# A change to a kernel

A Trainium2 kernel in raw Bass. Each change is traced through the code before it is run; then its result is given, and at the end why.

## The inputs

From the reference program:

~~~python
kernel_name = 'mk_conv_seq_d2_conv_nhwc768_r4_295d19'
~~~

The reference program's inputs, by name, type and shape:

~~~text
x: float32 [1, 48, 48, 192]
L0_conv_qkv_w: float32 [192, 576]
L0_conv_qkv_b: float32 [576]
L0_conv_proj_w: float32 [192, 192]
L0_conv_proj_b: float32 [192]
L0_conv_rel_pos_h: float32 [95, 16]
L0_conv_rel_pos_w: float32 [95, 16]
L0_conv_ln1_g: float32 [192]
L0_conv_ln1_b: float32 [192]
L0_conv_ln2_g: float32 [192]
L0_conv_ln2_b: float32 [192]
L0_conv_mlp_w1: float32 [192, 768]
L0_conv_mlp_b1: float32 [768]
L0_conv_mlp_w2: float32 [768, 192]
L0_conv_mlp_b2: float32 [192]
L1_conv_g1: float32 [192]
L1_conv_be1: float32 [192]
L1_conv_g2: float32 [192]
L1_conv_be2: float32 [192]
L1_conv_w1: float32 [8, 24, 24, 2]
L1_conv_b1: float32 [8, 24, 2]
L1_conv_w2: float32 [8, 24, 24, 2]
L1_conv_b2: float32 [8, 24, 2]
L1_conv_fc1_w: float32 [192, 768]
L1_conv_fc1_b: float32 [768]
L1_conv_fc2_w: float32 [768, 192]
L1_conv_fc2_b: float32 [192]
~~~

## The kernel

This version passes the check below. Parts that the changes do not touch are left out, as marked.

~~~python
from contextlib import ExitStack
import concourse.bass as bass
from concourse import mybir
F32 = mybir.dt.float32
F16 = mybir.dt.float16
ALU = mybir.AluOpType
ACT = mybir.ActivationFunctionType
AX = mybir.AxisListType.X
ds = bass.ds
S = 48
N = S * S
C = 192
C2 = C // 2
NH = 12
HD = C // NH
SCALE = HD ** -0.5
T = 96
NT = N // T
CT = 4
NC = NT // CT
CW = CT * T
HID = 4 * C
HM = HID // 128
KT = N // 128
QW = 2 * CW
NQ = N // QW
STEPS = NQ * KT
GS = STEPS // NQ
MP = 5
MW = 464
# ... lines 31 to 37 stand in the diff
R3 = S // 3
NV = 9
QR = 3 * HD + 4 * R3
# ... lines 41 to 55 left out
def wait_used(eng, sem, count):
    if not (isinstance(count, int) and count <= 0):
        eng.wait_ge(sem, count)
def norm_chunk(dve, nc, src, stats, mv, rstd, dst, sem, n, dst_free, beside_root=lambda: None):
    dve.nop(nofuse=True)
    for t in range(CT):
        ins = nc.vector.bn_stats(stats[:, t, :], src[:, t, :])
# ... lines 63 to 66 left out
        ins = nc.vector.bn_aggr(mv[:, t, :], stats[:, t, :])
    ins.then_inc(sem["mean"], 1)
    dve.wait_ge(sem["mean"], n + 1)
    nc.vector.tensor_scalar(rstd[:, 0, :], mv[:, :, 1], EPS, None, ALU.add).then_inc(sem["var"], 1)
    beside_root()
    dve.wait_ge(sem["rstd"], n + 1)
    dst_free()
    for t in range(CT):
        ins = nc.vector.tensor_scalar(dst[:, t, :], src[:, t, :], mv[:, t, 0:1], rstd[:, 1, t:t + 1],
                                      ALU.subtract, ALU.mult)
    ins.then_inc(sem["out"], 1)
def norm_root(pool, nc, rstd, sem, n):
    pool.wait_ge(sem["var"], n + 1)
    nc.gpsimd.tensor_tensor(rstd[:, 1, :], rstd[:, 0, :], rstd[:, 2, :], ALU.pow).then_inc(sem["rstd"], 1)
def build(nc, d, out):
    ctx = ExitStack()
    with ctx:
        def sb(name, shape, dt=F32, where=ctx):
            return where.enter_context(nc.sbuf_tensor(name, shape, dt))
        def sem(name):
            return ctx.enter_context(nc.semaphore(name))
# ... lines 88 to 94 stand in the diff
        attn = sb("attn", [T, NT, C])
        v_all = sb("v_all", [128, NH, KT, HD])
        w_qkv = sb("w_qkv", [C2 + 1, 2, 3 * C])
        w_proj = sb("w_proj", [C2, 2, C])
        w_up = [sb("w_up0", [C2, 2, 2, HID], F16)]
        w_dn = [sb("w_dn0", [128, 2, HM, C], F16)]
        b_up = [sb(f"b_up{i}", [128, HM]) for i in range(2)]
        gain = [sb(f"gain{i}", [C2, 2]) for i in range(3)]
# ... lines 103 to 109 stand in the diff
        dft_h = sb("dft_h", [2 * S, 2, 2 * S])
        f_w = sb("f_w", [C2, 2, 2, 2, C2])
# ... lines 112 to 114 left out
        xin = sb("xin", [T, CT, C])
        xh2 = [sb(f"xh{i}", [T, CT, C]) for i in range(2)]
# ... lines 117 to 137 stand in the diff
            r3 = sb("r3", [T, NT, C], F32, r)
        qc, kc = (sb(n, [128, 2, N], F16) for n in ("qc", "kc"))
# ... lines 140 to 147 stand in the diff
            o_sb = sb("o_sb", [128, 2, CW], F32, r)
            w_up_f = [sb(f"w_up_f{i}", [C2, 2, HID], F32, r) for i in range(2)]
            w_dn_f = [sb(f"w_dn_f{i}", [128, HM, C], F32, r) for i in range(2)]
        with ExitStack() as r:
            hid_f = sb("hid_f", [128, HM, CW], F32, r)
# ... lines 153 to 170 left out
        ps = ctx.enter_context(nc.psum_tensor("ps", [128, 8, 512], F32))
        first_in = sem("first_in")
# ... lines 173 to 179 left out
        x_hi = sem("x_hi")
        x_lo = sem("x_lo")
# ... lines 182 to 189 stand in the diff
        ln1 = norm_sems("ln1")
        t1_ps = sem("t1_ps")
        xnt_ok = sem("xnt_ok")
        kq_ps = sem("kq_ps")
        kq_hi = sem("kq_hi")
        kq_lo = sem("kq_lo")
# ... lines 196 to 205 stand in the diff
        k_in = [sem("k_in0"), sem("k_in1")]
        qv_in = [sem("qv_in0"), sem("qv_in1")]
        wk_ok = sem("wk_ok")
        rel_pair = sem("rel_pair")
# ... lines 210 to 231 left out
        up0 = {k: sem(f"mlp0_{k}") for k in ("up_ps", "act", "hi", "lo", "dn_ps", "sum")}
        up1 = {k: sem(f"mlp1_{k}") for k in ("up_ps", "act", "hi", "lo", "dn_ps", "sum")}
# ... lines 234 to 260 left out
        y_out = sem("y_out")
        block = ctx.enter_context(nc.Block())
# ... lines 263 to 269 stand in the diff
        def load_consts(eng):
            load(eng, w_proj[:, :, :], d["L0_conv_proj_w"].rearrange("(k p) n -> p k n", p=C2))
            for i, bu in enumerate(("L0_conv_mlp_b1", "L1_conv_fc1_b")):
# ... lines 273 to 277 left out
            for i, nm in enumerate(("L0_conv_proj_b", "L0_conv_mlp_b2", "L1_conv_g1", "L1_conv_be1", "L1_conv_fc2_b")):
                load(eng, rows[:, i, :], d[nm].rearrange("(o c) -> o c", o=1).to_broadcast([T, C]))
# ... lines 280 to 284 left out
            for r in range(2):
                load(eng, f_b2[r * S:(r + 1) * S, :], d["f_b2"][r:r + 1, :].to_broadcast([S, C]))
# ... lines 287 to 292 left out
        def wait_consts(eng):
            eng.wait_ge(consts, ALL_CONSTS)
# ... lines 295 to 300 stand in the diff
                k = x // 6 * 5 + x % 6 + LEAD
                if x % 6 < 5:
                    if not (last and k // GU >= NQ - 1):
                        at[x].append(("max", k // GU + 1, k % GU))
                elif k % GU == GROUP_K and not (last and k // GU >= NQ):
                    at[x].append(("mt", k // GU, 0))
            for q in range(NQ):
                if not (first and q == 0):
                    at[2 * q * GS + 11].append(("out", q - 1, 0))
# ... lines 310 to 318 left out
        before = [("max", 0, k) for k in range(GU)] + [("max", 1, k) for k in range(LEAD)]
# ... lines 320 to 328 left out
        def ring_slot(n, p, u):
            if is_at(n, NH - 1) and flat(n)[u][:2] == ("out", 1):
# ... lines 331 to 333 left out
            return (p * STEPS + s) % 4
        RING = 3
# ... lines 336 to 352 stand in the diff
            first(w_qkv[0:C2, :, :], d["L0_conv_qkv_w"].rearrange("(k p) n -> p k n", p=C2))
            first(w_qkv[C2:C2 + 1, 1, :], d["L0_conv_qkv_b"])
# ... lines 355 to 361 stand in the diff
                if c + 3 < NC:
                    load_x(c + 3)
                sp.wait_ge(kq_lo, c * 4 + 4)
# ... lines 365 to 382 stand in the diff
                for r, part in enumerate((0, 0, 1)):
                    sp.dma_start(ka[r * HD:(r + 1) * HD, p, :],
# ... lines 385 to 402 stand in the diff
                b = (p + q) % 2
                sp.wait_ge(unit_ok, count)
                sp.dma_start(m_d[b].rearrange("(k t) -> k t", t=128), mneg[:, :]).then_inc(m_out, 16)
                sp.wait_ge(m_out, 16 * (n * NQ + q + 1))
                sp.dma_start(qv[QR:QR + 1, b, :, :],
                             m_d[b:b + 1, :].unsqueeze(1).to_broadcast([1, NV, QW])).then_inc(qv_in[b], 16)
            def period(n, p):
                last = is_at(n, NH - 1)
# ... lines 411 to 418 left out
                if not is_at(n, NH - 2):
# ... lines 420 to 422 left out
                m_through_dram(n + 1, 1 - p, 0, units_to(n, "mt", NQ))
# ... lines 424 to 438 stand in the diff
            load_qv(0, 0, 0)
            m_through_dram(0, 0, 0, before.index(("mt", 0, 0)) + 1)
            load_c(1, 1)
            for i, (up, dn) in enumerate((("L0_conv_mlp_w1", "L0_conv_mlp_w2"), ("L1_conv_fc1_w", "L1_conv_fc2_w"))):
# ... lines 443 to 447 left out
            rounds(sp, NH // 2 - 1, two_periods)
            period(NH - 2, 0)
            period(NH - 1, 1)
            def load_xr(c):
                wait_used(sp, xb_ok, c)
                sp.dma_start(xin[:, :, :], x_t[:, ds(c * CT, CT), :]).then_inc(xr_in, 16)
            u1_t = u1_d.rearrange("(t a) r k c -> (a r k) t c", a=2)
            u2_t = u2_d.rearrange("(t a) r k c -> (a r k) t c", a=2)
            def store_u1(c):
                sp.wait_ge(u_ok, c + 1)
                sp.dma_start(u1_t[:, ds(c * CT, CT), :], u_sb[:, :, :]).then_inc(u_out, 16)
# ... lines 459 to 466 left out
            sp.wait_ge(u_out, 16 * NC)
            def f_load(g):
                for r in range(2):
                    sp.dma_start(f_in[r * S:(r + 1) * S, g % 2, :, :],
                                 u1_d[:, r, ds(g * KG, KG), :]).then_inc(f_in_ok[g % 2], 16)
# ... lines 472 to 484 left out
            def load_u2(c):
                wait_used(sp, iw_ps, c)
                sp.dma_start(u_sb[:, :, :], u2_t[:, ds(c * CT, CT), :]).then_inc(u2_in, 16)
            def store_out(c):
                sp.wait_ge(up1["sum"], c + 1)
                sp.dma_start(out_t[:, ds(c * CT, CT), :], y_sb[:, :, :]).then_inc(y_out, 16)
# ... lines 491 to 497 left out
            store_out(NC - 1)
            sp.wait_ge(y_out, 16 * NC)
        @block.gpsimd
        def _(pool):
            nc.gpsimd.memset(rstd[:, 2, :], -0.5).then_inc(exponent, 1)
# ... lines 503 to 505 left out
                ins = nc.gpsimd.memset(xnt[i][C2:C2 + 1, :, :], 1.0)
# ... lines 507 to 516 stand in the diff
            def copy_v(n, p):
                nc.gpsimd.tensor_copy(v_ext[:, p, :, 0:HD],
                                      v_all[:, ds(n, 1), :, :].rearrange("p o j c -> p (o j) c")).then_inc(v_in, 1)
# ... lines 520 to 522 left out
            for w in w_up_f + w_dn_f:
                nc.gpsimd.tensor_scalar(w[:, :, :], w[:, :, :], WS, None, ALU.mult).then_inc(w_scaled, 1)
            pool.wait_ge(w_scaled, 4)
            for i in range(2):
                for f, hi in ((w_up_f[i], w_up[i][:, :, 0, :]), (w_dn_f[i], w_dn[i][:, 0, :, :])):
                    nc.gpsimd.tensor_copy(hi, f[:, :, :]).then_inc(w_hi, 1)
            pool.wait_ge(w_hi, 4)
            for i in range(2):
                for f, hi, lo in ((w_up_f[i], w_up[i][:, :, 0, :], w_up[i][:, :, 1, :]),
                                  (w_dn_f[i], w_dn[i][:, 0, :, :], w_dn[i][:, 1, :, :])):
                    nc.gpsimd.tensor_tensor(lo, f[:, :, :], hi, ALU.subtract).then_inc(w_pair, 1)
# ... lines 534 to 538 left out
            def lo_of_hidden(c, sems, tiles=range(HM)):
                for m in tiles:
                    pool.wait_ge(sems["hi"], c * HM + m + 1)
                    nc.gpsimd.tensor_tensor(hid[:, m, 1, :], hid_f[:, m, :], hid[:, m, 0, :],
                                            ALU.subtract).then_inc(sems["lo"], 1)
            def residual(c):
                pool.wait_ge(xr_in, 16 * (c + 1))
                wait_used(pool, x1_ok, c)
                nc.gpsimd.tensor_tensor(xb[:, :, :], xin[:, :, :],
                                        rows[:, 0:1, :].to_broadcast([T, CT, C]), ALU.add).then_inc(xb_ok, 1)
            def bias_into(c, row, norm, done):
                pool.wait_ge(norm["out"], c + 1)
                x1_c = x1[:, ds(c * CT, CT), :]
                nc.gpsimd.tensor_tensor(x1_c, x1_c, rows[:, row:row + 1, :].to_broadcast([T, CT, C]),
                                        ALU.add).then_inc(done, 1)
# ... lines 554 to 564 left out
            def skip(c):
                pool.wait_ge(h1_ok, c + 1)
                nc.gpsimd.tensor_tensor(r3[:, ds(c * CT, CT), :], h1[:, :, :], y_sb[:, :, :],
                                        ALU.add).then_inc(r3_ok, 1)
# ... lines 569 to 572 left out
            skip(NC - 1)
            def block1(c, more):
                lo_of_hidden(c, up1, range(POOL_TILES))
                if more:
                    norm_root(pool, nc, rstd, ln4, c + 1)
                    bias_into(c + 1, 4, ln4, x3b_ok)
            norm_root(pool, nc, rstd, ln4, 0)
            bias_into(0, 4, ln4, x3b_ok)
# ... lines 581 to 590 stand in the diff
            def in_key_order(x):
                return x.rearrange("p (j a b) -> p a j b", j=3, b=R3)
            def gain_bias(c):
                act.wait_ge(t1_ps, c + 1)
                wait_used(act, v_ps, c - 1)
                for k in range(2):
                    nc.scalar.activation(xnt[c % 2][0:C2, k, :], ps[0:C2, k, 0:CW], ACT.Identity,
                                         bias=shift[0][:, k:k + 1], scale=gain[0][:, k:k + 1])
                    nc.scalar.activation(in_key_order(xnk[c % 2][0:C2, k, :]),
                                         ps[0:C2, k, 0:CW].rearrange("p (a j b) -> p a j b", j=3, b=R3),
# ... lines 601 to 645 stand in the diff
            def attn_transposed(c, bank=4):
                act.wait_ge(at_ps, c + 1)
                wait_used(act, pr_ps, c)
                nc.scalar.activation(at_t[:, :, :], ps[0:C2, bank:bank + 2, 0:CW], ACT.Copy).then_inc(att_ok, 1)
            def norm_transposed(c, i, ps_sem, done, bank=4):
                act.wait_ge(ps_sem, c + 1)
                wait_used(act, x_lo, c + i * NC)
                for k in range(2):
                    nc.scalar.activation(xnt_f[:, k, :], ps[0:C2, bank + k, 0:CW], ACT.Identity,
                                         bias=shift[1 + i][:, k:k + 1], scale=gain[1 + i][:, k:k + 1])\
                      .then_inc(done, 1)
                act.wait_ge(done, 2 * c + 2)
                nc.scalar.activation(chunk_of(xnt_all, c)[:, :, 0, :], xnt_f[:, :, :], ACT.Copy).then_inc(x_hi, 1)
# ... lines 659 to 678 left out
            def out_group(n, p, q):
                par = (NQ * p + q) % 2
# ... lines 681 to 687 left out
                nc.scalar.activation(o_sb[:, par, :], ps[:, 7, 0:CW], ACT.Copy).then_inc(o_ok, 1)
            wait_consts(act)
            nc.scalar.activation(f_wn[:, :, :], f_w[:, 0, :, 1, :], ACT.Copy, scale=-1.0).then_inc(fw_neg, 1)
# ... lines 691 to 698 left out
            def gelus(c, i, sems, between):
                wait_used(act, sems["lo"], c * HM)
                def hi(m):
                    act.wait_ge(sems["act"], c * HM + m + 1)
                    nc.scalar.activation(hid[:, m, 0, :], hid_f[:, m, :], ACT.Copy).then_inc(sems["hi"], 1)
                for m in range(HM):
# ... lines 705 to 707 left out
                    nc.scalar.activation(hid_f[:, m, :], ps[:, m % 2, 0:CW], ACT.Gelu,
                                         bias=b_up[i][:, m:m + 1], scale=1 / WS).then_inc(sems["act"], 1)
# ... lines 710 to 714 left out
            def spectrum(c):
                act.wait_ge(fw_ps, c + 1)
                wait_used(act, u_out, 16 * c)
                nc.scalar.activation(u_sb[:, :, :].rearrange("p (a b) c -> p a (b c)", a=2),
                                     ps[0:4 * KF, 6:8, 0:2 * C], ACT.Copy).then_inc(u_ok, 1)
# ... lines 720 to 731 left out
            def f_transformed(g):
                act.wait_ge(fh_ps, g + 1)
                wait_used(act, f1_ps, g)
                nc.scalar.activation(f_x[:, :, :, :, :].rearrange("p a k r h -> p a (k r h)"),
                                     ps[0:C2, 0:2, 0:KG * 2 * S], ACT.Copy).then_inc(fx_ok, 1)
            def f_inverse(g):
# ... lines 738 to 741 left out
                nc.scalar.activation(f_u[:, 4, :], ps[0:2 * S, 6, 0:C], ACT.Copy).then_inc(fu_ok, 1)
# ... lines 743 to 765 left out
        def _(pe):
            def mm(o, l, r, start=True, stop=True):
                return nc.tensor.matmul(o, l, r, start=start, stop=stop)
# ... lines 769 to 774 left out
            pe.wait_ge(first_in, FIRST)
            def transpose_chunk(c):
                pe.wait_ge(ln1["out"], c + 1)
# ... lines 778 to 782 left out
            for c in range(NC):
# ... lines 784 to 786 left out
                for i in range(4):
                    wait_used(pe, kq_lo, 4 * (c - 1) + i + 1)
                    col = (C if i < 2 else 0) + (i % 2) * C2
                    xn = (xnk if i < 2 else xnt)[c % 2]
                    mm(ps[0:C2, 2 + i, 0:CW], w_qkv[0:C2, 0, col:col + C2], xn[0:C2, 0, :], stop=False)
                    mm(ps[0:C2, 2 + i, 0:CW], w_qkv[:, 1, col:col + C2], xn[:, 1, :],
# ... lines 793 to 795 left out
                for j in range(3):
                    o = ps[:, 6 + j // 2, (j % 2) * C:(j % 2 + 1) * C]
# ... lines 798 to 837 stand in the diff
                other = group // NQ % 2 if group > 0 else 0
                hp, q = (p + other) % 2, group % NQ
                if kind == "max" and q == 0 and k == 0:
                    pe.wait_ge(c_in[hp], 128 * (heads_like(n, p) + 1 + (p if other else 0)))
                if not (isinstance(count, int) and count < RING):
                    ends = is_at(n, NH - 1) and kind == "out" and group > 0
                    pe.wait_ge(unit_ok, count - (0 if ends else RING - 1))
                if kind == "max":
                    qt, w = q * GT + k // MP, k % MP * MW
                    end = min(w + MW, N)
# ... lines 848 to 860 left out
            def attn_transposed(c, bank=4):
                pe.wait_ge(at_ok, c + 1)
                wait_used(pe, xn2_ok, 2 * c)
                transposes(at_c, bank).then_inc(at_ps, 1)
# ... lines 865 to 871 left out
            def norm_transposed(c, norm, done, bank=4):
                pe.wait_ge(norm["out"], c + 1)
                transposes(xh2[0], bank).then_inc(done, 1)
            def heads_like(n, p):
                return half[0] if half[0] is not None else n // 2
            half = [None]
            for u, unit in enumerate(before):
# ... lines 879 to 882 left out
            def scores(n, p, s, j):
                k0, q = (s % GS) * 128, s // GS
                if j == 0 and (s >= 2 or not is_at(n, 0)):
# ... lines 886 to 892 stand in the diff
                    ins.then_inc(s_ps, 1)
            def values(n, p, s):
# ... lines 895 to 898 left out
                for e in range(2):
                    for j in range(2):
                        r = 32 * (2 * e + j)
                        ins = nc.tensor.matmul(ps[r:r + 32, 7, 0:CW], v_ext[:, p, (s + e) % GS, :],
# ... lines 903 to 906 left out
            def period(n, p):
                at, u = units_of(n), 0
                pe.wait_ge(k_in[p], 48 * (heads_like(n, p) + 1))
# ... lines 910 to 948 left out
            def up(c, i, sems, before_tile):
# ... lines 950 to 961 left out
                pe.wait_ge(x_hi, i * NC + c + 1)
                hi_products(0)
                hi_products(1)
                pe.wait_ge(x_lo, i * NC + c + 1)
# ... lines 966 to 972 left out
            def down(c, i, sems, half_way):
# ... lines 974 to 985 left out
                pe.wait_ge(sems["hi"], (c + 1) * HM - 1)
# ... lines 987 to 989 left out
                pe.wait_ge(sems["hi"], (c + 1) * HM)
                for t in (0, 2):
                    hi_products(t, range(HM - 1, HM))
                pe.wait_ge(sems["lo"], (c + 1) * HM)
# ... lines 994 to 1024 left out
            pe.wait_ge(u_ok, NC - 1)
# ... lines 1026 to 1062 left out
            pe.wait_ge(up0["sum"], NC)
            pe.wait_ge(u_ok, NC)
# ... lines 1065 to 1088 left out
        def _(dve):
            def norm1(c):
                dve.wait_ge(x_in[c % 2], 16 * (c // 2 + 1))
                norm_chunk(dve, nc, xin2[c % 2], stats, mv, rstd, xh2[c % 2], ln1, c,
# ... lines 1093 to 1107 stand in the diff
                    nc.vector.tensor_tensor(lo, x, hi, ALU.subtract).then_inc(kq_lo, 1)
                dve.wait_ge(v_ps, c + 1)
                for j in range(3):
# ... lines 1111 to 1137 stand in the diff
                nc.vector.tensor_tensor(x[:, :, 1, :], xnt_f[:, :, :], x[:, :, 0, :], ALU.subtract).then_inc(x_lo, 1)
            def projected(c, bank=6):
                dve.wait_ge(pr_ps, c + 1)
                dve.wait_ge(xb_ok, c + 1)
                x1_c = x1[:, ds(c * CT, CT), :]
                nc.vector.tensor_tensor(x1_c.rearrange("p (a b) c -> p a (b c)", a=2), ps[0:T, bank:bank + 2, 0:2 * C],
                                        xb[:, :, :].rearrange("p (a b) c -> p a (b c)", a=2),
                                        ALU.add).then_inc(x1_ok, 1)
# ... lines 1146 to 1148 left out
            def ring_unit(n, p, unit, count, slot):
# ... lines 1150 to 1161 left out
                elif kind == "mt":
                    if not (is_at(n, 0) and group == 0):
                        dve.wait_ge(m_out, 16 * (n * NQ + group))
                    nc.vector.tensor_scalar(mneg[:, :], ps[0:GT, slot, 0:128], -1.0, None,
                                            ALU.mult).then_inc(unit_ok, 1)
                else:
# ... lines 1168 to 1174 left out
                    nc.vector.tensor_tensor(a.rearrange("p (h t) c -> p h t c", h=2), o[:, :, :, 0:HD],
                                            r.unsqueeze(3).to_broadcast([T, 2, CT, HD]),
                                            ALU.mult).then_inc(unit_ok, 1)
# ... lines 1178 to 1194 left out
            def mlp_sum(c, sems, res_ok, free):
# ... lines 1196 to 1198 left out
                nc.vector.scalar_tensor_tensor(out=y_sb[:, :, :].rearrange("p (a b) c -> p a (b c)", a=2),
                                               in0=ps[0:T, 2:4, 0:2 * C], scalar=1 / WS,
                                               in1=x1[:, ds(c * CT, CT), :].rearrange("p (a b) c -> p a (b c)", a=2),
                                               op0=ALU.mult, op1=ALU.add).then_inc(sems["sum"], 1)
            def block0(c, more):
# ... lines 1204 to 1212 left out
                nc.vector.tensor_tensor(h1[:, :, :], xh2[1][:, :, :],
                                        rows[:, 2:3, :].to_broadcast([T, CT, C]), ALU.mult).then_inc(h1_mul, 1)
                dve.wait_ge(h1_mul, c + 1)
                nc.vector.tensor_tensor(h1[:, :, :], h1[:, :, :],
                                        rows[:, 3:4, :].to_broadcast([T, CT, C]), ALU.add).then_inc(h1_ok, 1)
            chunks(dve, block0)
            for g in range(G):
# ... lines 1220 to 1227 left out
                nc.vector.tensor_tensor(f_y[:, 4, :], ps[0:2 * S, 6, 0:C], f_b2[:, :], ALU.add).then_inc(fy_ok, 1)
# ... lines 1229 to 1232 left out
                nc.vector.tensor_tensor(f_o[:, :, :], f_y[:, :, :], f_c[:, :, :], ALU.subtract).then_inc(fo_ok, 1)
            dve.wait_ge(r3_ok, NC)
            def lo_of_hidden(c, tiles):
                for m in tiles:
                    dve.wait_ge(up1["hi"], c * HM + m + 1)
                    nc.vector.tensor_tensor(hid[:, m, 1, :], hid_f[:, m, :], hid[:, m, 0, :],
                                            ALU.subtract).then_inc(up1["lo"], 1)
            def inverse(c, beside_root):
                dve.wait_ge(iw_ps, c + 1)
                x3_c = x1[:, ds(c * CT, CT), :]
                nc.vector.tensor_tensor(x3_c.rearrange("p (a b) c -> p a (b c)", a=2), ps[0:T, 6:8, 0:2 * C],
                                        r3[:, ds(c * CT, CT), :].rearrange("p (a b) c -> p a (b c)", a=2),
                                        ALU.add).then_inc(x3_ok, 1)
# ... lines 1246 to 1263 left out
def constants():
# ... lines 1265 to 1267 left out
    mask = np.zeros((128, 3), np.float32)
# ... lines 1269 to 1278 left out
    row, col = rh % R3 == x, rw % R3 == x
    c["c_onehot"] = np.concatenate([row, row, col, col, np.ones((1, N))]).astype(np.float16)
    c["c_onehot_c"] = np.concatenate([rh == r[:, None], rw == r[:, None]]).astype(np.float16)
    esel = np.zeros((S, 2 * HD), np.float16)
# ... lines 1283 to 1307 left out
def kernel(**inputs):
# ... lines 1309 to 1316 left out
    for short, name in (("c_rel_h", "L0_conv_rel_pos_h"), ("c_rel_w", "L0_conv_rel_pos_w")):
        table = np.ascontiguousarray(inputs[name])
# ... lines 1319 to 1331 left out
~~~

## The check

Each version is built for the chip and then run in the instruction-level simulator with its race detector on. The run must end, and the outputs must be finite and agree with the reference within bounds. A version can fail by a data race, a semaphore race, a deadlock, NaN or inf, wrong values, a read of memory that it has not written, or a refusal by the build. The simulator fills memory that was never written with NaN and refuses most reads of bytes that still belong to an earlier tile. The race detector takes semaphore waits and drains, with what follows from them, as order. Queue order serves between TensorE's matmuls and transposes, except in the row-tile case below; on another engine it does not order a compute instruction's write after an earlier compute instruction's read, whatever the distance. It also counts as data races, when nothing orders them, two engines on one PSUM bank and 32-partition quadrant, reads included; two matmuls from different row tiles of one tiling mode into one bank and quadrant; and two Pool instructions in which different Q7 cores both read or both write the same 16 partitions, the cores being counted from each operand's start partition. A wait on an engine's compute instruction covers its earlier compute instructions. Most reads of SBUF or PSUM bytes last written under another tensor's name are refused, padding included.

## Change 1, to the kernel above

~~~diff
--- before.py
+++ after.py
@@ -31,7 +31,9 @@
 GT = KT // NQ
 GU = GT * MP
 LEAD = 15
-NG = 6
+H3 = 3
+OR = 6
+OT = S // OR
 KF = S // 2 + 1
 NB = 8
 BS = C // NB
@@ -88,7 +90,8 @@
         def norm_sems(name):
             return {k: sem(f"{name}_{k}") for k in ("stats", "mean", "var", "rstd", "out")}
         kq_d = nc.dram_tensor("kq_d", (2, 2, C, N), F16).ap()
-        q_d = nc.dram_tensor("q_d", (2, NH, 128, N), F16).ap()
+        qw_d = nc.dram_tensor("qw_d", (2, C, N), F16).ap()
+        rel_d = nc.dram_tensor("rel_d", (2, NH, 2 * S, N), F16).ap()
         m_d = nc.dram_tensor("m_d", (2, QW), F16).ap()
         u1_d = nc.dram_tensor("u1_d", (S, 2, KF, C), F32).ap()
         u2_d = nc.dram_tensor("u2_d", (S, 2, KF, C), F32).ap()
@@ -103,7 +106,7 @@
         shift = [sb(f"shift{i}", [C2, 2]) for i in range(3)]
         rows = sb("rows", [T, 5, C])
         ident = sb("ident", [128, 128])
-        mask = sb("mask", [128, 3])
+        mask = sb("mask", [2 * S, 3])
         sel = sb("sel", [128, 2, HD + 1])
         dft_w = sb("dft_w", [T, 4 * KF])
         idft_w = sb("idft_w", [4 * KF, T])
@@ -117,21 +120,21 @@
         stats = sb("stats", [T, CT, 6])
         mv = sb("mv", [T, CT, 2])
         rstd = sb("rstd", [T, 3, CT])
-        tmp16 = sb("tmp16", [128, 4, 2 * NG * S], F16)
+        khlw = sb("khlw", [C2, 2, 2, 2, CW], F16)
         mx_p = sb("mx_p", [128, KT, MP])
         mx = sb("mx", [128, KT])
         mneg = sb("mneg", [GT, 128], F16)
         rden = sb("rden", [T, 2 * CT])
-        esel = sb("esel", [S, 2 * HD], F16)
+        half_of = sb("half_of", [2 * S, 2])
         with ExitStack() as r:
             khl = sb("khl", [C2, 2, 4, 2, CW], F16, r)
-            rel = [sb(f"rel{i}", [S, S, S], F32, r) for i in range(2)]
-            rel_hi = [sb(f"rel_hi{i}", [S, S, S], F16, r) for i in range(2)]
+            rel = [sb(f"rel{i}", [2 * S, S, S], F32, r) for i in range(2)]
+            rel_hi = [sb(f"rel_hi{i}", [2 * S, S, S], F16, r) for i in range(2)]
             xnt = [sb(f"xnt{i}", [C2 + 1, 2, CW], F32, r) for i in range(2)]
             xnk = [sb(f"xnk{i}", [C2 + 1, 2, CW], F32, r) for i in range(2)]
             xin2 = [xin, sb("xin1", [T, CT, C], F32, r)]
         with ExitStack() as r:
-            stage = [sb(f"stage{i}", [128, NG, N], F16, r) for i in range(2)]
+            stage = [[sb(f"stage_{part}{i}", [2 * S, H3, N], F16, r) for part in ("hi", "lo")] for i in range(2)]
         with ExitStack() as r:
             x1 = sb("x1", [T, NT, C], F32, r)
             xnt_all = sb("xnt_all", [C2, NC, 2, 2, CW], F16, r)
@@ -140,8 +143,8 @@
         qv = sb("qv", [128, 2, NV, QW], F16)
         ka = sb("ka", [128, 2, N], F16)
         with ExitStack() as r:
-            q48 = sb("q48", [128, NH, N], F16, r)
-            stat = [sb(f"stat{i}", [128, S, 128], F16, r) for i in range(2)]
+            q96 = [sb(f"q96_{k}", [2 * S, 2, H3, N], F16, r) for k in ("h", "w")]
+            stat = [sb(f"stat{i}", [2 * S, S, 2 * S], F16, r) for i in range(2)]
         with ExitStack() as r:
             v_ext = sb("v_ext", [128, 2, KT, 32], F32, r)
             prob = sb("prob", [128, 4, QW], F32, r)
@@ -182,8 +185,7 @@
         exponent = sem("exponent")
         ones_row = sem("ones_row")
         rel_in = sem("rel_in")
-        zeroed = sem("zeroed")
-        stat_sel = sem("stat_sel")
+        halves = sem("halves")
         rel_h16 = sem("rel_h16")
         stat_done = sem("stat_done")
         x_in = [sem("x_in0"), sem("x_in1")]
@@ -196,10 +198,13 @@
         v_ps = sem("v_ps")
         v_ok = sem("v_ok")
         kq_out = [sem("kq_out0"), sem("kq_out1")]
-        q48_in = [sem("q48_in"), sem("q48_in_last")]
+        qw_ok = sem("qw_ok")
+        kqw_out = [sem("kqw_out0"), sem("kqw_out1")]
+        qh_in = [sem(f"qh_in{i}") for i in range(NC // 2)]
+        qw_in = sem("qw_in")
         op_ps = sem("op_ps")
         op_hi = sem("op_hi")
-        op_out = sem("op_out")
+        op_lo = sem("op_lo")
         q_out = [sem("q_out0"), sem("q_out1")]
         onehot_in = [sem("onehot_in_k"), sem("onehot_in_c")]
         c_in = [sem("c_in0"), sem("c_in1")]
@@ -263,7 +268,7 @@
         x_t = d["x"].rearrange("(t p) c -> p t c", p=T)
         out_t = out.rearrange("(t p) c -> p t c", p=T)
         NCONST = [0]
-        FIRST = 16 * 6
+        FIRST = 16 * 5
         def load(eng, dst, src):
             eng.dma_start(dst, src, allow_slow_non_contiguous=True).then_inc(consts, 16)
             NCONST[0] += 16
@@ -295,6 +300,7 @@
         ALL_CONSTS = 16 * (1 + 4 + 2 + 5 + 4 + 1 + 2 + 2 * NB)
         assert GU * 6 == 2 * GS * 5
         GROUP_K = LEAD % 5 + 5
+        STORES = 16 * 12
         def units(first, last):
             at = {x: [] for x in range(2 * STEPS)}
             for x in range(2 * STEPS):
@@ -336,17 +342,35 @@
         assert U_HEAD % RING == 0 and MW * (MP - 1) < N <= MW * MP <= 512 * MP
         POOL_TILES = 4
         AT_SLOT, PROJECT_SLOT, NORM_SLOT = 64, 72, 92
+        def operand_tiles(s, i):
+            b = 2 * (i % 4)
+            if s % 2 == 0:
+                o = [x[:, :, i * OR * S:(i + 1) * OR * S].rearrange("p n (b y) -> p b n y", b=2) for x in stage[s % 2]]
+                return o, ps[0:2 * S, b:b + 2, 0:9 * S].rearrange("p b (n y) -> p b n y", n=H3)
+            o = [x[:, :, :].rearrange("p n (h w) -> p (n h) w", w=S)[:, :, i * OR:(i + 1) * OR]
+                 .rearrange("p x (b y) -> p x b y", b=2) for x in stage[s % 2]]
+            return o, ps[0:2 * S, b:b + 2, 0:9 * S].rearrange("p b (x y) -> p x b y", y=3)
         @block.sync
         def _(sp):
             def load_x(c):
                 wait_used(sp, ln1["out"], c - 1)
                 sp.dma_start(xin2[c % 2][:, :, :], x_t[:, c * CT:(c + 1) * CT, :]).then_inc(x_in[c % 2], 16)
-            def load_q48(c):
-                sp.wait_ge(kq_out[c % 2], 64 * (c // 2 + 1))
-                for r, part in enumerate((0, 1, 0)):
-                    sp.dma_start(q48[r * HD:(r + 1) * HD, :, c * CW:(c + 1) * CW],
-                                 kq_d[1, part, :, c * CW:(c + 1) * CW].rearrange("(n c) t -> c n t", c=HD))\
-                      .then_inc(q48_in[c == NC - 1], 16)
+            def load_q96(k, c2):
+                cols = slice(2 * c2 * CW, 2 * (c2 + 1) * CW)
+                for e in range(2):
+                    for r, part in enumerate((0, 1, 0)):
+                        src = (kq_d[1, part], qw_d[part])[k][:, cols].rearrange("(x e c) t -> e c x t", e=2, c=HD)
+                        row = e * S + r * HD
+                        dst = q96[k][row:row + HD, :, :, cols].rearrange("p g i t -> p (g i) t")
+                        sp.dma_start(dst, src[e]).then_inc(qw_in if k else qh_in[c2], 16)
+            def load_q_rows(c2):
+                for c in (2 * c2, 2 * c2 + 1):
+                    sp.wait_ge(kq_out[c % 2], 64 * (c // 2 + 1))
+                load_q96(0, c2)
+            def load_q_columns(c2):
+                for c in (2 * c2, 2 * c2 + 1):
+                    sp.wait_ge(kqw_out[c % 2], 32 * (c // 2 + 1))
+                load_q96(1, c2)
             def first(dst, src):
                 sp.dma_start(dst, src, allow_slow_non_contiguous=True).then_inc(first_in, 16)
             load_x(0)
@@ -355,7 +379,6 @@
             first(gain[0][:, :], d["L0_conv_ln1_g"].rearrange("(k p) -> p k", p=C2))
             first(shift[0][:, :], d["L0_conv_ln1_b"].rearrange("(k p) -> p k", p=C2))
             first(ident[:, :], d["c_ident"])
-            first(mask[:, :], d["c_mask"])
             load_x(1)
             load_x(2)
             for c in range(NC):
@@ -365,18 +388,25 @@
                 for i in range(4):
                     dst = kq_d[i // 2, :, (i % 2) * C2:(i % 2 + 1) * C2, c * CW:(c + 1) * CW]
                     sp.dma_start(dst.rearrange("l p t -> p l t"), khl[:, c % 2, i, :, :]).then_inc(kq_out[c % 2], 16)
-                if c > 0:
-                    load_q48(c - 1)
-            load_q48(NC - 1)
+                if c in (2, 4):
+                    load_q_rows(c // 2 - 1)
+                sp.wait_ge(qw_ok, c * 2 + 2)
+                for i in range(2):
+                    dst = qw_d[:, i * C2:(i + 1) * C2, c * CW:(c + 1) * CW]
+                    sp.dma_start(dst.rearrange("l p t -> p l t"), khlw[:, c % 2, i, :, :]).then_inc(kqw_out[c % 2], 16)
+                if c in (2, 4):
+                    load_q_columns(c // 2 - 1)
+            load_q_rows(NC // 2 - 1)
+            load_q_columns(NC // 2 - 1)
             load_consts(sp)
             def load_c(n, p):
-                parts = [(qc[0:HD, p, :], q_d[0, ds(n, 1), 0:HD, :]),
+                parts = [(qc[0:HD, p, :], kq_d[1, 0:1, ds(n * HD, HD), :]),
                          (kc[0:HD, p, :], kq_d[0, 0:1, ds(n * HD, HD), :])]
                 for i in range(3):
                     r = HD + i * R3
-                    parts.append((qc[r:r + R3, p, :], q_d[0, ds(n, 1), 2 * HD + 2 * i * R3:2 * HD + (2 * i + 1) * R3, :]))
+                    parts.append((qc[r:r + R3, p, :], rel_d[0, ds(n, 1), 2 * i * R3:(2 * i + 1) * R3, :]))
                     r += S
-                    parts.append((qc[r:r + R3, p, :], q_d[1, ds(n, 1), HD + 2 * i * R3:HD + (2 * i + 1) * R3, :]))
+                    parts.append((qc[r:r + R3, p, :], rel_d[1, ds(n, 1), 2 * i * R3:(2 * i + 1) * R3, :]))
                 for dst, src in parts:
                     sp.dma_start(dst, src.rearrange("o p t -> (o p) t")).then_inc(c_in[p], 16)
             def load_k(n, p):
@@ -385,18 +415,19 @@
                                  kq_d[0, part:part + 1, ds(n * HD, HD), :].rearrange("o p t -> (o p) t"))\
                       .then_inc(k_in[p], 16)
             def load_qv(n, q, b):
-                def rows(ab, r0, r1):
-                    return q_d[ab, ds(n, 1), r0:r1, q * QW:(q + 1) * QW].rearrange("o p t -> p o t")
+                def rows(ab, i):
+                    return rel_d[ab, ds(n, 1), 2 * i * R3:2 * (i + 1) * R3, q * QW:(q + 1) * QW]\
+                        .rearrange("o p t -> p o t").to_broadcast([2 * R3, 3, QW])
                 v3 = qv[:, b, :, :].rearrange("p (i j) t -> p i j t", j=3)
-                parts = [(qv[0:2 * HD, b, :, :], rows(0, 0, 2 * HD).to_broadcast([2 * HD, NV, QW])),
-                         (qv[2 * HD:3 * HD, b, :, :], rows(1, 0, HD).to_broadcast([HD, NV, QW]))]
+                parts = [(qv[r * HD:(r + 1) * HD, b, :, :],
+                          kq_d[1, part:part + 1, ds(n * HD, HD), q * QW:(q + 1) * QW]
+                          .rearrange("o p t -> p o t").to_broadcast([HD, NV, QW]))
+                         for r, part in enumerate((0, 1, 0))]
                 for i in range(3):
                     r = 3 * HD
-                    parts.append((v3[r:r + 2 * R3, i, :, :],
-                                  rows(0, 2 * HD + 2 * i * R3, 2 * HD + 2 * (i + 1) * R3).to_broadcast([2 * R3, 3, QW])))
+                    parts.append((v3[r:r + 2 * R3, i, :, :], rows(0, i)))
                     r += 2 * R3
-                    parts.append((v3[r:r + 2 * R3, :, i, :],
-                                  rows(1, HD + 2 * i * R3, HD + 2 * (i + 1) * R3).to_broadcast([2 * R3, 3, QW])))
+                    parts.append((v3[r:r + 2 * R3, :, i, :], rows(1, i)))
                 for dst, src in parts:
                     sp.dma_start(dst, src).then_inc(qv_in[b], 16)
             def m_through_dram(n, p, q, count):
@@ -424,15 +455,20 @@
             for s in range(4):
                 g, ab = s // 2, s % 2
                 if s == 3:
-                    sp.wait_ge(q_out[0], 32)
+                    sp.wait_ge(q_out[0], 2 * STORES)
                     for p in range(2):
                         sp.dma_start(kc[HD:HD + 2 * S, p, :], d["c_onehot_c"]).then_inc(onehot_in[1], 16)
-                    sp.wait_ge(q_out[1], 16)
+                    sp.wait_ge(q_out[1], STORES)
                     load_c(0, 0)
-                sp.wait_ge(op_out, (s + 1) * S // 2)
-                sp.dma_start(q_d[ab, g * NG:(g + 1) * NG].rearrange("n p t -> p n t"),
-                             stage[s % 2][:, :, :]).then_inc(q_out[s % 2], 16)
-            sp.wait_ge(q_out[1], 32)
+                sp.wait_ge(op_lo, (s + 1) * OT)
+                for e in range(2):
+                    for hl in range(2):
+                        for i in range(3):
+                            heads, row = rel_d[ab, 2 * H3 * g:2 * H3 * (g + 1)], (2 * i + hl) * R3
+                            sp.dma_start(heads[:, row:row + R3, :].rearrange("(i e) p t -> e p i t", e=2)[e],
+                                         stage[s % 2][hl][e * S + i * R3:e * S + (i + 1) * R3, :, :])\
+                              .then_inc(q_out[s % 2], 16)
+            sp.wait_ge(q_out[1], 2 * STORES)
             for p in range(2):
                 sp.dma_start(ka[3 * HD:QR + 1, p, :], d["c_onehot"]).then_inc(onehot_in[0], 16)
             load_k(0, 0)
@@ -507,10 +543,25 @@
             ins.then_inc(ones_row, 1)
             pool.wait_ge(ones_row, 1)
             nc.gpsimd.memset(f_w[:, :, :, :, :], 0.0).then_inc(fw_zero, 1)
-            nc.gpsimd.memset(stat[1][0:S, :, HD + 2 * S:], 0.0).then_inc(zeroed, 1)
+            def columns_first(c):
+                wait_used(pool, kqw_out[c % 2], 32 * (c // 2))
+                for i in range(2):
+                    pool.wait_ge(kq_lo, 4 * c + 3 + i)
+                    nc.gpsimd.tensor_copy(khlw[:, c % 2, i, :, :].rearrange("p l (w h) -> p l w h", w=S),
+                                          khl[:, c % 2, 2 + i, :, :].rearrange("p l (h w) -> p l w h", w=S))\
+                      .then_inc(qw_ok, 1)
+            norm_root(pool, nc, rstd, ln1, 0)
+            norm_root(pool, nc, rstd, ln1, 1)
+            nc.gpsimd.memset(half_of[:, :], 0.0).then_inc(halves, 1)
+            pool.wait_ge(halves, 1)
+            nc.gpsimd.memset(half_of[0:S, 0:1], 1.0).then_inc(halves, 1)
+            pool.wait_ge(halves, 2)
+            nc.gpsimd.tensor_scalar(half_of[:, 1:2], half_of[:, 0:1], -1.0, 1.0, ALU.mult, ALU.add).then_inc(halves, 1)
             for c in range(NC):
-                norm_root(pool, nc, rstd, ln1, c)
-            pool.wait_ge(op_ps, 2 * S)
+                if c + 2 < NC:
+                    norm_root(pool, nc, rstd, ln1, c + 2)
+                columns_first(c)
+            pool.wait_ge(op_ps, 4 * OT)
             nc.gpsimd.memset(v_ext[:, :, :, HD:HD + 1], 1.0)
             nc.gpsimd.memset(v_ext[:, :, :, HD + 1:32], 0.0).then_inc(v_one, 1)
             pool.wait_ge(v_ok, 3 * NC)
@@ -581,10 +632,11 @@
             chunks(pool, block1)
         @block.scalar
         def _(act):
-            act.dma_start(rel[0][:, :, :], d["c_rel_h"]).then_inc(rel_in, 16)
-            act.dma_start(rel[1][:, :, :], d["c_rel_w"]).then_inc(rel_in, 16)
-            act.dma_start(esel[:, :], d["c_esel"]).then_inc(rel_in, 16)
             act.wait_ge(first_in, FIRST)
+            for e in range(2):
+                act.dma_start(rel[0][e * S:(e + 1) * S, :, :], d["c_rel_h"]).then_inc(rel_in, 16)
+                act.dma_start(rel[1][e * S:(e + 1) * S, :, :], d["c_rel_w"]).then_inc(rel_in, 16)
+                act.dma_start(mask[e * S:(e + 1) * S, :], d["c_mask"][0:S, :]).then_inc(rel_in, 16)
             nc.scalar.activation(w_qkv[0:C2, :, C:2 * C], w_qkv[0:C2, :, C:2 * C], ACT.Copy, scale=SCALE)
             nc.scalar.activation(w_qkv[C2:C2 + 1, 1, C:2 * C], w_qkv[C2:C2 + 1, 1, C:2 * C], ACT.Copy,
                                  scale=SCALE).then_inc(wk_ok, 1)
@@ -601,45 +653,37 @@
                                          ACT.Identity, bias=shift[0][:, k:k + 1],
                                          scale=gain[0][:, k:k + 1]).then_inc(xnt_ok, 1)
             gain_bias(0)
-            act.wait_ge(rel_in, 48)
-            for i in range(2):
+            def table_hi(i):
+                act.wait_ge(rel_in, 96)
                 nc.scalar.activation(rel_hi[i][:, :, :], rel[i][:, :, :], ACT.Copy).then_inc(rel_h16, 1)
-            def selectors():
-                nc.scalar.activation(stat[0][0:S, :, 0:2 * HD],
-                                     esel[:, :].unsqueeze(1).to_broadcast([S, S, 2 * HD]), ACT.Copy)
-                nc.scalar.activation(stat[1][0:S, :, 0:HD],
-                                     esel[:, 0:HD].unsqueeze(1).to_broadcast([S, S, HD]), ACT.Copy)\
-                  .then_inc(stat_sel, 1)
-            def table(i, l):
-                c0 = (2 * HD, HD)[i]
-                act.wait_ge(rel_pair, 2)
-                o = stat[i][0:S, :, c0:c0 + 2 * S].rearrange("p x (i l r) -> p x i l r", l=2, r=R3)
-                nc.scalar.activation(o[:, :, :, l, :], rel_hi[i][:, :, :].rearrange("p x (i r) -> p x i r", r=R3),
-                                     ACT.Copy).then_inc(stat_done, 1)
+            def table(i, e):
+                act.wait_ge(rel_pair, i + 1)
+                act.wait_ge(halves, 3)
+                nc.scalar.activation(stat[i][:, :, e * S:(e + 1) * S], rel_hi[i][:, :, :], ACT.Copy,
+                                     scale=half_of[:, e:e + 1]).then_inc(stat_done, 1)
             for c in range(NC):
                 if c + 1 < NC:
                     gain_bias(c + 1)
-                if c == 1:
-                    selectors()
-                elif c > 1:
+                if c < 2:
+                    table_hi(c)
+                else:
                     table((c - 2) // 2, c % 2)
                 wait_used(act, kq_out[c % 2], 64 * (c // 2))
+                wait_used(act, qw_ok, 2 * (c - 1))
                 for i in range(4):
                     act.wait_ge(kq_ps, 4 * c + i + 1)
                     nc.scalar.activation(khl[:, c % 2, i, 0, :], ps[0:C2, 2 + i, 0:CW], ACT.Copy).then_inc(kq_hi, 1)
-            def op_hi_of(i, ab, par, first):
-                act.wait_ge(op_ps, i + 1)
-                if not first:
-                    act.wait_ge(op_out, i - 3)
-                nc.scalar.activation(tmp16[:, par, :].rearrange("p (a b) -> p a b", a=2),
-                                     ps[:, 2 * par:2 * par + 2, 0:NG * S], ACT.Copy,
-                                     scale=mask[:, ab:ab + 1]).then_inc(op_hi, 1)
-            for par in range(4):
-                op_hi_of(par, 0, par, True)
+            for p in range(2):
+                act.wait_ge(kq_out[p], 64 * NC // 2)
+            act.wait_ge(qw_ok, 2 * NC)
+            act.wait_ge(stat_done, 4)
             for s in range(4):
-                with act.Fori(s * S // 8 + (s == 0), (s + 1) * S // 8) as i:
-                    for par in range(4):
-                        op_hi_of(4 * i + par, s % 2, par, False)
+                if s >= 2:
+                    act.wait_ge(q_out[s % 2], STORES)
+                for i in range(OT):
+                    act.wait_ge(op_ps, s * OT + i + 1)
+                    out_hi, x = operand_tiles(s, i)
+                    nc.scalar.activation(out_hi[0], x, ACT.Copy).then_inc(op_hi, 1)
             def attn_chunk(c):
                 wait_used(act, at_ps, c)
                 nc.scalar.activation(at_c[:, :, :], attn[:, ds(c * CT, CT), :], ACT.Copy).then_inc(at_ok, 1)
@@ -798,40 +842,31 @@
                     mm(o, xk[0:C2, 0, j * 128:(j + 1) * 128], w_qkv[0:C2, 0, 2 * C:3 * C], stop=False)
                     ins = mm(o, xk[:, 1, j * 128:(j + 1) * 128], w_qkv[:, 1, 2 * C:3 * C], start=False)
                 ins.then_inc(v_ps, 1)
-            pe.wait_ge(q48_in[0], 48 * (NC - 1))
             pe.wait_ge(stat_done, 4)
-            pe.wait_ge(stat_sel, 1)
-            pe.wait_ge(zeroed, 1)
             pe.wait_ge(v_ok, 3 * NC)
             pe.wait_ge(kq_lo, 4 * NC)
-            def op_tile(s, i, tile, par, first):
-                g, ab = s // 2, s % 2
-                if not first:
-                    pe.wait_ge(op_out, tile - 3)
-                for j in range(2):
-                    r = 2 * i + j
-                    if ab == 0:
-                        q = q48[0:S, g * NG:(g + 1) * NG, ds(r * S, S)]
+            def op_tile(s, i):
+                g, tile = s // 2, s * OT + i
+                if tile >= 4:
+                    pe.wait_ge(op_lo, tile - 3)
+                for j in range(OR):
+                    r, bank = OR * i + j, ps[0:2 * S, 2 * (i % 4) + j // 3, 0:9 * S]
+                    if s % 2 == 0:
+                        x = q96[0][:, g, :, r * S:(r + 1) * S]
+                        o = bank.rearrange("p (n y) -> p n y", n=H3)[:, :, (j % 3) * S:(j % 3 + 1) * S]
                     else:
-                        q = q48[0:S, g * NG:(g + 1) * NG, :].rearrange("p n (h w) -> p n w h", w=S)[:, :, ds(r, 1), :]
-                        q = q.rearrange("p n o h -> p n (o h)")
-                    ins = mm(ps[:, 2 * par + j, 0:NG * S].rearrange("p (n w) -> p n w", n=NG),
-                             stat[ab][0:S, ds(r, 1), :].rearrange("p o m -> p (o m)"), q)
+                        x = q96[1][:, g, :, :].rearrange("p i (b w h) -> p (i b) w h", b=NC, w=S)[:, :, r, :]
+                        o = bank.rearrange("p (x z y) -> p x z y", y=3, z=8)[:, :, :, j % 3]
+                    ins = mm(o, stat[s % 2][:, r, :], x)
                 ins.then_inc(op_ps, 1)
             for s in range(4):
-                base = s * S // 2
-                if s == 0:
-                    for par in range(4):
-                        op_tile(0, par, par, par, True)
-                with pe.Fori(1 if s == 0 else 0, NC - (s == 0)) as i:
-                    for par in range(4):
-                        op_tile(s, 4 * i + par, 4 * i + par + base, par, False)
-                if s == 0:
-                    pe.wait_ge(q48_in[1], 48)
-                    for par in range(4):
-                        tile = 4 * (NC - 1) + par
-                        op_tile(s, tile, tile, par, False)
-            pe.wait_ge(op_out, 2 * S)
+                for i in range(OT):
+                    if s == 0:
+                        pe.wait_ge(qh_in[(OR * (i + 1) - 1) // 16], 96)
+                    elif s == 1 and i == 0:
+                        pe.wait_ge(qw_in, 96 * NC // 2)
+                    op_tile(s, i)
+            pe.wait_ge(op_lo, 4 * OT)
             pe.wait_ge(onehot_in[1], 32)
             def ring_unit(n, p, unit, count, slot):
                 kind, group, k = unit
@@ -886,7 +921,7 @@
                     pe.wait_ge(p_ok, n * STEPS + s - 1)
                 v = (2 - s % GS // 6) * 3 + 2 - s % 3
                 if s % GS == 0 and j == 0:
-                    pe.wait_ge(qv_in[(p + q) % 2], 144 * (3 * heads_like(n, p) + (3 * p + q) // 2 + 1))
+                    pe.wait_ge(qv_in[(p + q) % 2], 160 * (3 * heads_like(n, p) + (3 * p + q) // 2 + 1))
                 ins = mm(ps[:, 3 + 2 * (s % 2) + j, 0:CW], ka[0:QR + 1, p, k0:k0 + 128],
                          qv[0:QR + 1, (p + q) % 2, v, j * CW:(j + 1) * CW])
                 if j == 1:
@@ -1093,15 +1128,16 @@
                            lambda: wait_used(dve, t1_ps, c - 1))
             norm1(0)
             norm1(1)
-            dve.wait_ge(rel_h16, 2)
-            dve.wait_ge(first_in, FIRST)
-            for i in range(2):
+            def table_parts(i):
+                dve.wait_ge(rel_h16, i + 1)
                 nc.vector.scalar_tensor_tensor(out=rel_hi[i][:, :, :], in0=rel_hi[i][:, :, :],
-                                               scalar=mask[0:S, 2:3], in1=rel[i][:, :, :],
+                                               scalar=mask[:, 2:3], in1=rel[i][:, :, :],
                                                op0=ALU.mult, op1=ALU.add).then_inc(rel_pair, 1)
             for c in range(NC):
                 if c + 2 < NC:
                     norm1(c + 2)
+                if c < 2:
+                    table_parts(c)
                 for i in range(4):
                     dve.wait_ge(kq_hi, 4 * c + i + 1)
                     lo, hi, x = khl[:, c % 2, i, 1, :], khl[:, c % 2, i, 0, :], ps[0:C2, 2 + i, 0:CW]
@@ -1111,27 +1147,16 @@
                     nc.vector.tensor_copy(v_all[:, :, ds(c * 3 + j, 1), :].rearrange("p n o c -> p n (o c)"),
                                           ps[:, 6 + j // 2, (j % 2) * C:(j % 2 + 1) * C]
                                           .rearrange("p (n c) -> p n c", c=HD)).then_inc(v_ok, 1)
-            def operand(s, i, tile, par):
-                g, ab = s // 2, s % 2
-                dve.wait_ge(op_hi, tile + 1)
-                st = stage[s % 2]
-                if ab == 0:
-                    o = st[:, :, ds(i * 2 * S, 2 * S)].rearrange("p n (r w) -> p r n w", r=2)
-                else:
-                    o = st[:, :, :].rearrange("p n (h w) -> p w n h", w=S)[:, ds(i * 2, 2), :, :]
-                nc.vector.tensor_tensor(o, ps[:, 2 * par:2 * par + 2, 0:NG * S].rearrange("p r (n w) -> p r n w", n=NG),
-                                        tmp16[:, par, :].rearrange("p (r n w) -> p r n w", r=2, n=NG),
-                                        ALU.subtract).then_inc(op_out, 1)
             for p in range(2):
                 dve.wait_ge(kq_out[p], 64 * NC // 2)
             dve.wait_ge(stat_done, 4)
             for s in range(4):
                 if s >= 2:
-                    dve.wait_ge(q_out[s % 2], 16)
-                base = s * S // 2
-                with dve.Fori(0, S // 8) as i:
-                    for par in range(4):
-                        operand(s, 4 * i + par, 4 * i + par + base, par)
+                    dve.wait_ge(q_out[s % 2], STORES)
+                for i in range(OT):
+                    dve.wait_ge(op_hi, s * OT + i + 1)
+                    (out_hi, out_lo), x = operand_tiles(s, i)
+                    nc.vector.tensor_tensor(out_lo, x, out_hi, ALU.subtract).then_inc(op_lo, 1)
             def lo_of_input(c, i):
                 dve.wait_ge(x_hi, i * NC + c + 1)
                 x = chunk_of(xnt_all, c)
~~~

### Trace

1. The hunks, in order.
- Constants: `NG` gives way to `H3 = 3`, `OR = 6`, `OT = 8`.
- DRAM: `q_d` gives way to `qw_d`, `rel_d`.
- SBUF: `mask` is [96, 3]; new `khlw`, `half_of`; `rel`, `rel_hi` have 96 partitions; `stage` is four tensors [96, 3, N]; new `q96`; `stat` is [96, 48, 96].
- Semaphores: new `halves`, `qw_ok`, `kqw_out`, `qh_in`, `qw_in`, `op_lo`; `zeroed`, `stat_sel`, `q48_in`, `op_out` go.
- `FIRST = 16 * 5`, `STORES = 192`, new `operand_tiles`.
- SP: `load_q96`, `qw_d` stores, `load_c` and `load_qv` sources, 12 stores per stage.
- Pool: `columns_first`, `half_of`, reordered `norm_root`.
- ACT: six table DMAs, `table_hi`, `table`, hi copies into `stage`.
- PE: new `op_tile` on banks 0 to 7; `qv_in` count 160.
- DVE: `table_parts`, lo subtractions into `stage`.

2. Counts. Five `first` calls remain (two `w_qkv`, `gain`, `shift`, `ident`): 80 = `FIRST`. `rel_in` has six DMAs, 96, and `table_hi` waits for all. `load_q96` issues 2 × 3 DMAs, 96 per `qh_in[c2]`; `qw_in` totals 288 = `96 * NC // 2`. `load_qv` has 3 + 6 parts plus the `m_d` load, 10 × 16 = 160; the old 8 + 1 gave 144. `load_c` keeps 8 parts, 128. Stage stores: 12 × 16 = `STORES`. `op_ps` ends at 32 = `4 * OT`.

3. Can a later DMA fill a wait on `kqw_out`? Chunk c + 2 stores after `qw_ok` ≥ 2c + 6, which Pool raises only after `kqw_out[c % 2]` ≥ 32(c // 2 + 1). At c = 2 SP issues the chunk 2 stores and then waits for `kqw_out[0]` ≥ 32; Pool had already seen 32, and SP follows Pool through `qw_ok` ≥ 6. `load_q_rows` has the same shape through ACT's `kq_out` wait and `kq_lo`. For `q_out[0]`, the s = 2 stores follow `op_lo` ≥ 24, behind DVE's wait for 192. Each threshold is met by one set of increments.

4. Space. Region starts are not printed. Phase-one `khl` + `rel` + `rel_hi` + `xnt` + `xnk` + `xin1` = 12288 + 18432 + 9216 + 6144 + 6144 + 3072 = 55296 bytes per partition; `stage` = 4 × 13824 = 55296, as before. `q96` = 2 × 27648 = 55296, as `q48`; `stat` shrinks to 18432. `khlw` takes 6144 against 4608 for `tmp16`. Growth is small.

5. `stage` reuses the bytes of `khl`, `rel`, `rel_hi`, `xnt`. ACT now writes it, after `kq_out` ≥ 192, `qw_ok` ≥ 12 (Pool's reads of `khl`), `stat_done` ≥ 4 (its own reads of `rel_hi`, and through `rel_pair` DVE's reads of `rel`) and `op_ps`, behind PE's `v_ok` ≥ 18. DVE lacks a `qw_ok` wait but waits on `op_hi`, which follows ACT's. Rewrites at s ≥ 2 wait for `q_out` on both engines.

6. `khl` slots: ACT at chunk c waits `qw_ok` ≥ 2(c − 1), both copies of chunk c − 2. At c = 2 that is 2, at c = 5 it is 8. DVE's lo write follows `kq_hi`.

7. Deadlock? Pool: roots 0, 1, 2, columns 0, root 3, columns 1. DVE: `norm1` 0, 1, 2, `table_parts(0)`, lo of chunk 0, `norm1(3)`. Root 3 needs `var` 4, issued after lo 0, and columns 0 needs only `kq_lo` ≥ 4. `table_hi(0)` follows `gain_bias(1)`; PE's transpose order in lines 778 to 786 is left out. `table` at c = 2 needs `rel_pair` ≥ 1, raised at DVE c = 0. SP at chunk c waits on `qw_ok`, which needs from SP only loads and stores issued earlier. `load_x(c + 3)` needs `ln1["out"]` ≥ c + 2, already passed for c > 0; at c = 0 it needs `norm1(1)`, whose load is already issued. No cycle in the printed lines.

8. PSUM. Tile t uses banks 2(i % 4), +1; PE waits `op_lo` ≥ t − 3, the DVE read of tile t − 4 on those banks (8 tiles per stage keeps the phase). ACT reads after `op_ps`, DVE after `op_hi`, so the two never share a bank at once. Three matmuls per bank each carry `start=True`; the Trainium skill's "PSUM — Partial Sum Buffer" states that this clears bits, not data, and nothing accumulates here. Even s: columns n·144 + (j % 3)·48 cover 0 to 431. Odd s: 18 × 8 positions at step 3, offsets 0 to 2, cover 432.

9. Index maps. Channel (x e c): head 2x + e, x = 3g + i; the store view `(i e)` over heads 6g.. agrees. Even s: bank b column y is token i·288 + b·144 + y, rows 6i + 3b + y // 48, matching r. Odd s: `qw_d` holds each chunk as (w, h) with h = 8; x index ((i·6 + b)·8 + z) = i·48 + global h, matching `(n h)`; w = 6i + 3b + y. `qh_in` index: i = 2 needs row 17, `qh_in[1]`; i = 7 row 47, `qh_in[2]`. The mask hi/lo rows repeat per half, and `c_mask[0:S]` is a slice of a [128, 3] array.

10. The `halves` chain on Pool. The first memset of `half_of[:, :]`, wait 1, memset of `half_of[0:S, 0:1]`, wait 2, then `tensor_scalar`: each write is ordered. All start at partition 0, so cores line up. The `columns_first` copies read and write from partition 0 as well. After the removed `zeroed` memset, the `f_w` memset is followed by `norm_root`, on other bytes. `stat` is now fully written by the four `table` calls, 96 columns.

11. `norm_root` reads `rstd[:, 2, :]`; its `exponent` wait lies in lines left out. The moved ACT DMAs now follow `first_in`, and DVE's dropped `first_in` wait covered `mask`, now covered by `rel_h16` behind `rel_in` ≥ 96.

12. Operand legality. ACT `table` reads fp16 and takes a fp32 [96, 1] scale; the activation and DVE patterns from `operand_tiles` have three free dims. The odd-s matmul has moving [96, 18, 8] and a strided PSUM output of two free dims after `[:, :, :, j % 3]`; strides only slow it. Each DMA has a contiguous last dim; `(g i)` merges since both are whole dims of `q96`; `(i b)` merges as N = 6 × 384. Pool touches SBUF only.

13. Later reuse of the `q96`/`stat` bytes by `v_ext`: Pool waits `op_ps` ≥ 32, the last matmul. SP's `ka`, `kc` loads lie outside the scoped regions. `load_c` reads `kq_d[1, 0]`, complete after the `kq_out` waits in `load_q_rows`; at s = 3 it reads `rel_d[0]` and `rel_d[1]` of head 0, stored at s = 0 and 1 and waited for. Line 441 `load_c(1, 1)` follows `q_out[1]` ≥ 384.

14. One write-after-read remains: `table_parts` rewrites `rel_hi` in place after `rel_h16`; `table` reads after `rel_pair`. `khlw` rewrites wait for `kqw_out`.

15. Weighing. No printed line yields a certain fault. The riskiest new access is ACT's write into `stage` over `khl` while Pool may read it, closed by `act.wait_ge(qw_ok, 2 * NC)`. Residual risk lies in builder acceptance of the strided patterns and in unprinted lines. The forecast is a pass.

Verdict before the run: it passes the check (chance of passing: 66 in 100).

### Result

The version passed the check. It also gave the right result on a Trainium2 chip.

## Why change 1 passed

A near version failed with a data race:

~~~text
RaceCondition: Single-core race (core 0)
WRITE(khl) without proper synchronization with prior op READ(khl) which is Pool instruction #27, but this WRITE is only synchronized with Pool instructions through #26.
Prior Instruction I-1052 :  PL TensorCopy wait:S[kq_lo]>=15 out=[dt.float16@khlw_set+1536:[[3072, 96], [1, 768]]] in=[dt.float16@khl_set+4608:[[6144, 96], [384, 2], [1, 48], [48, 8]]]  update:S[qw_ok]++1
Current Instruction I-1443 : ACT Activation wait:S[kq_ps]>=23 out=[dt.float16@khl_set+4608:[[6144, 96], [1, 384]]] in=[dt.float32@ps_set+2048:[[4096, 96], [1, 384]], 0, 1, 0] func=ActivationFunctionType.Copy  update:S[kq_hi]++1
~~~

From that version to this one:

~~~diff
--- before.py
+++ after.py
@@ -670,4 +670,5 @@
                     table((c - 2) // 2, c % 2)
                 wait_used(act, kq_out[c % 2], 64 * (c // 2))
+                wait_used(act, qw_ok, 2 * (c - 1))
                 for i in range(4):
                     act.wait_ge(kq_ps, 4 * c + i + 1)
~~~

The change gives `khl` a new reader: Pool's `columns_first(c)` copies `khl[:, c % 2, 2 + i, :, :]` into `khlw` and raises `qw_ok` once per copy. The buffer has two slots, so ACT overwrites slot `c % 2` two chunks later. The old `wait_used(act, kq_out[c % 2], 64 * (c // 2))` counted the SP stores, the sole readers on another queue that it had to count; it does not cover Pool's copies of chunk c − 2. The rule comes from the check: a write after another engine's read needs a semaphore wait. `wait_used(act, qw_ok, 2 * (c - 1))` supplies it: both copies of chunk c − 2.

The near version lacks that line. Offset 4608 = 3072 + 2 × 768 is slot 1, i = 2. The read I-1052 waits `kq_lo>=15` = 4·3 + 3, chunk 3's first copy; the write I-1443 waits `kq_ps>=23` = 4·5 + 3, chunk 5. The added wait there is `qw_ok` ≥ 8; I-1052 is the seventh increment. Earlier chunks were likely ordered by accident: Pool issues root c + 2 before `columns_first(c)`, so root c follows the copies of c − 3, and root 5 follows `columns_first(2)`, which ACT inherits before chunk 4 through `gain_bias(5)`. No `ln1` root follows `columns_first(3)`.

The trace in hindsight. The forecast was right. Step 6 decided it, with the right counts, 2 at c = 2 and 8 at c = 5, the chunk that raced in the near version. Step 15 named the `stage` overwrite as riskiest; the only failure shown is the `khl` slot reuse.

Step 14 mislabels its case: `table_parts` reads and rewrites `rel_hi` after ACT's write, not after another engine's read, and the write-after-read in that step is the `khlw` rewrite; the orders it names hold. Step 13's claim that the `ka`, `kc` loads lie outside the scoped regions is unsupported: `qc`, `kc`, `qv` and `ka` are allocated after the scope of `stage` has closed and total 9216 + 9216 + 27648 + 9216 = 55296 bytes, the size of `stage`, so they likely take its bytes. SP's waits for `2 * STORES`, on `q_out[0]` before the `kc` loads and on `q_out[1]` before the `ka` loads, would order that reuse.

Steps 7, 9 and 11 rested on left-out lines (transpose order, mask contents, the `exponent` wait), step 12 on builder acceptance. The build, simulator run and separate chip run settle these.

To carry over. When a change adds a reader on another engine to a double-buffered tensor in raw Bass, check that the engine that overwrites the slot waits on that reader's semaphore, directly or through another engine's wait, with the count for chunk c − 2. Test the last trips, where indirect orderings through other waits run out.
